# A change to a kernel

A Trainium2 kernel in raw Bass for eight cores. Each change is traced through the code before it is run; then its result is given, and at the end why.

## The inputs

From the reference program:

~~~python
kernel_name = 'mk_seq_postln_d1_jaxref_1024_643cee'
def setup_inputs(seed: int = 0):
    np.random.seed(seed)
    _w = jnp.asarray
    def _L0_attn_setup():
        import jax, jax.numpy as jnp
        import numpy as np
        import math
        NUM_HEADS = 8
        D_HEAD = 128
        DEPTH = 1
        LAMBDA_INIT = 0.8 - 0.6 * math.exp(-0.3 * DEPTH)
        EPS = 1e-05
        key = jax.random.key(seed)
        ks = jax.random.split(key, 10)
        B, N, D = (2, 2048, 1024)
        s = 0.02
        return {'X': jax.random.normal(ks[0], (B, N, D), jnp.float32), 'Wq': jax.random.normal(ks[1], (2 * D_HEAD * NUM_HEADS, D), jnp.float32) * s, 'Wk': jax.random.normal(ks[2], (2 * D_HEAD * NUM_HEADS, D), jnp.float32) * s, 'Wv': jax.random.normal(ks[3], (2 * D_HEAD * NUM_HEADS, D), jnp.float32) * s, 'Wo': jax.random.normal(ks[4], (D, 2 * D_HEAD * NUM_HEADS), jnp.float32) * s, 'lambda_q1': jax.random.normal(ks[5], (NUM_HEADS, D_HEAD), jnp.float32) * 0.1, 'lambda_k1': jax.random.normal(ks[6], (NUM_HEADS, D_HEAD), jnp.float32) * 0.1, 'lambda_q2': jax.random.normal(ks[7], (NUM_HEADS, D_HEAD), jnp.float32) * 0.1, 'lambda_k2': jax.random.normal(ks[8], (NUM_HEADS, D_HEAD), jnp.float32) * 0.1, 'rms_scale': jnp.ones((2 * D_HEAD,), jnp.float32)}
    _L0_attn_in = _L0_attn_setup()
    def _L0_ffn_setup():
        import jax, jax.numpy as jnp
        import numpy as np
        B, S, H = (2, 2048, 1024)
        E, K, F_EXP, F_SHARED = (16, 2, 512, 1024)
        key = jax.random.key(seed)
        ks = jax.random.split(key, 9)
        sc = 1.0 / np.sqrt(H)
        scf = 1.0 / np.sqrt(F_EXP)
        scfs = 1.0 / np.sqrt(F_SHARED)
        return {'x': jax.random.normal(ks[0], (B, S, H), dtype=jnp.float32), 'router_w': jax.random.normal(ks[1], (H, E), dtype=jnp.float32) * sc, 'gate_w': jax.random.normal(ks[2], (E, H, F_EXP), dtype=jnp.float32) * sc, 'up_w': jax.random.normal(ks[3], (E, H, F_EXP), dtype=jnp.float32) * sc, 'down_w': jax.random.normal(ks[4], (E, F_EXP, H), dtype=jnp.float32) * scf, 'shared_gate_w': jax.random.normal(ks[5], (H, F_SHARED), dtype=jnp.float32) * sc, 'shared_up_w': jax.random.normal(ks[6], (H, F_SHARED), dtype=jnp.float32) * sc, 'shared_down_w': jax.random.normal(ks[7], (F_SHARED, H), dtype=jnp.float32) * scfs}
    _L0_ffn_in = _L0_ffn_setup()
    _d = {
        "L0_attn_X": _L0_attn_in["X"],
        "L0_attn_Wq": _L0_attn_in["Wq"],
        "L0_attn_Wk": _L0_attn_in["Wk"],
        "L0_attn_Wv": _L0_attn_in["Wv"],
        "L0_attn_Wo": _L0_attn_in["Wo"],
        "L0_attn_lambda_q1": _L0_attn_in["lambda_q1"],
        "L0_attn_lambda_k1": _L0_attn_in["lambda_k1"],
        "L0_attn_lambda_q2": _L0_attn_in["lambda_q2"],
        "L0_attn_lambda_k2": _L0_attn_in["lambda_k2"],
        "L0_attn_rms_scale": _L0_attn_in["rms_scale"],
        "L0_ffn_router_w": _L0_ffn_in["router_w"],
        "L0_ffn_gate_w": _L0_ffn_in["gate_w"],
        "L0_ffn_up_w": _L0_ffn_in["up_w"],
        "L0_ffn_down_w": _L0_ffn_in["down_w"],
        "L0_ffn_shared_gate_w": _L0_ffn_in["shared_gate_w"],
        "L0_ffn_shared_up_w": _L0_ffn_in["shared_up_w"],
        "L0_ffn_shared_down_w": _L0_ffn_in["shared_down_w"],
    }
    _x0 = _d["L0_attn_X"]
    _d["L0_attn_X"] = jax.random.normal(jax.random.fold_in(jax.random.key(seed), 1), (8, 4096, 1024), dtype=_x0.dtype)
    del _x0
    return _d
~~~

## The kernel

This version passes the check below. Parts that the changes do not touch are left out, as marked.

~~~python
import math
import numpy as np
import concourse.bass as bass
import concourse.mybir as mybir
from concourse.bass_utils import run_bass_kernel_spmd
from contextlib import ExitStack
F32 = mybir.dt.float32
BF16 = mybir.dt.bfloat16
AF = mybir.ActivationFunctionType
ALU = mybir.AluOpType
AX = mybir.AxisListType
T = 4096
D = 1024
H = 8
DV = 256
NE = 16
FE = 512
FS = 1024
SCALE = 1.0 / math.sqrt(128.0)
LAMBDA_INIT = 0.8 - 0.6 * math.exp(-0.3)
EPS = 1e-5
NU = H * 32
fIDENT, fONES, fRMSB, fLAM, fBIG = 0, 128, 256, 512, 640
bIDENT, bONES, bSEL = 0, 128, 256
bBIG = bSEL + 2048
# ... lines 26 to 29 left out
bQ = bBIG
bK = [bBIG + 8192, bBIG + 16384]
bV = [bBIG + 24576, bBIG + 32768]
bE1 = [bBIG + 40960, bBIG + 45056, bBIG + 49152]
bE2 = [bBIG + 53248, bBIG + 57344]
bPT = bBIG + 61440
bOST = bPT + 4096
bOTM = bOST + 1024
fD1 = [fBIG + 1024, fBIG + 1040]
fD2 = [fBIG + 1028, fBIG + 1044]
fDEN = [fBIG + 1056, fBIG + 1056 + 16]
fON = [fBIG + 1100, fBIG + 1100 + 256]
fSQ = fBIG + 1100 + 512
bWO = bBIG
bOB = [bWO + 16384, bWO + 24576]
# ... lines 45 to 56 left out
bCT = bG + 512
bRW = bCT + 1024
bCF = bRW + 128
# ... lines 60 to 68 left out
SEMS = (
    "ld_const", "ld_constg", "ones_set", "su_pe", "su_dve", "su_act",
    "ld_xt", "ld_wq", "ld_wk", "ld_wv", "pj_mm", "pj_ev", "pj_out",
    "ld_q", "ld_k", "ld_v", "s_mm", "exps", "dve_self", "act_self", "dens", "c1_done", "comb",
    "tr_mm", "tr_ev", "pv_mm", "epi", "t2_done", "rinv", "otm", "otr", "ose", "ot_out0", "ot_out1",
# ... lines 74 to 82 left out
def build_program():
    nc = bass.Bass("TRN2", target_bir_lowering=False)
    dt = nc.dram_tensor
    E = {}
# ... lines 87 to 93 left out
        E[n] = dt(n, s, F32, kind="ExternalInput").ap()
    E["self"] = dt("self", [NE, NE * 128], F32, kind="ExternalInput").ap()
    E["YT"] = dt("YT", [D, T], F32, kind="ExternalOutput").ap()
    for n, s, d in (("QTh", [2048, T], BF16), ("KTh", [2048, T], BF16), ("VH", [T, 2048], BF16),
                    ("OT", [2048, T], BF16), ("X1F", [D, T], F32), ("X1B", [D, T], BF16)):
        E[n] = dt(n, s, d, kind="Internal").ap()
    with ExitStack() as ctx:
        c = Ctx()
        c.E = E
        c.AB = ctx.enter_context(nc.sbuf_tensor("AB", [128, 73728], BF16))
        c.AF = ctx.enter_context(nc.sbuf_tensor("AFr", [128, 15488], F32))
        c.S1p = ctx.enter_context(nc.psum_tensor("S1p", [128, 1024], F32))
        c.S2p = ctx.enter_context(nc.psum_tensor("S2p", [128, 1024], F32))
        c.trp = [ctx.enter_context(nc.psum_tensor("trp0", [128, 1024], BF16)),
                 ctx.enter_context(nc.psum_tensor("trp1", [128, 1024], BF16))]
        c.ovp = ctx.enter_context(nc.psum_tensor("ovp", [128, 512], F32))
        c.pob = ctx.enter_context(nc.psum_tensor("pob", [128, 1024], BF16))
        S = Ctx()
        S.ld_const, S.ld_constg, S.ones_set, S.su_pe, S.su_dve, S.su_act = [
            ctx.enter_context(nc.semaphore(n)) for n in SEMS[:6]]
        s = {n: ctx.enter_context(nc.semaphore(n)) for n in SEMS[6:]}
        s.update(ld_const=S.ld_const, ld_constg=S.ld_constg, ones_set=S.ones_set,
                 su_pe=S.su_pe, su_dve=S.su_dve, su_act=S.su_act)
        with nc.Block() as block:
            @block.tensor
            def _(e):
                tensor_setup(e, c, s)
                tensor_proj(e, c, s)
                tensor_attn(e, c, s)
                tensor_wo(e, c, s)
                tensor_ffn(e, c, s)
            @block.scalar
            def _(e):
                scalar_setup(e, c, s)
                scalar_proj(e, c, s)
                scalar_attn(e, c, s)
                scalar_wo(e, c, s)
                scalar_ffn(e, c, s)
            @block.vector
            def _(e):
                vector_setup(e, c, s)
                vector_attn(e, c, s)
                vector_wo(e, c, s)
                vector_ffn(e, c, s)
            @block.gpsimd
            def _(e):
                gpsimd_all(e, c, s)
            @block.sync
            def _(e):
                sync_all(e, c, s)
    return nc
def views(c):
    def ab(off, n, p0=0, np_=128):
        return c.AB[p0:p0 + np_, off:off + n]
    def af(off, n, p0=0, np_=128):
        return c.AF[p0:p0 + np_, off:off + n]
    return ab, af
# ... lines 151 to 153 left out
def tensor_setup(e, c, s):
    ab, af = views(c)
    e.wait_ge(s["ld_const"], 16 * 7)
    e.matmul(c.ovp[:, 0:256], af(fONES, 128, 0, 1), af(fSM, DV, 0, 1), start=True, stop=True).then_inc(s["su_pe"], 1)
    e.wait_ge(s["su_dve"], 7)
    e.transpose(c.ovp[0:1, 256:264], af(fLs + 5, 1, 0, 8), af(fIDENT, 8, 0, 8)).then_inc(s["su_pe"], 1)
    e.wait_ge(s["su_dve"], 8)
    e.matmul(c.ovp[:, 264:272], af(fONES, 128, 0, 1), af(fLs + 6, 8, 0, 1), start=True, stop=True).then_inc(s["su_pe"], 1)
def vector_setup(e, c, s):
    ab, af = views(c)
# ... lines 164 to 180 left out
def scalar_setup(e, c, s):
    ab, af = views(c)
    e.wait_ge(s["su_dve"], 5)
    e.activation(af(fLs + 2, 2, 0, 8), af(fLs, 2, 0, 8), AF.Exp).then_inc(s["su_act"], 1)
def tensor_proj(e, c, s):
    ab, af = views(c)
# ... lines 187 to 207 left out
def scalar_proj(e, c, s):
    ab, af = views(c)
    for g in range(384):
        b = 512 * (g % 2)
        if g < 256:
            row, col, src = g // 8, g % 8, c.S1p
        else:
            row, col, src = 32 + (g - 256) // 4, g % 4, c.S2p
        if col == 0 and row >= 1:
            e.wait_ge(s["pj_out"], 16 * row)
        e.wait_ge(s["pj_mm"], g + 1)
        e.copy(ab(bSTG + 512 * col, 512), src[:, b:b + 512]).then_inc(s["pj_ev"], 1)
def tensor_span(e, c, s, u, j):
    ab, af = views(c)
    h, qt = u // 32, u % 32
    if j == 0 and qt == 0:
        e.wait_ge(s["ld_q"], 16 * (h + 1))
        e.wait_ge(s["ld_k"], 16 * (h + 1))
        e.wait_ge(s["ld_v"], 16 * (h + 1))
    for br in range(2):
        Sp = (c.S1p, c.S2p)[br]
        freed = 8 * u + 2 * j + br - 1
        if freed >= 1:
            e.wait_ge(s["exps"], freed)
        for half in range(2):
            mm = e.matmul(Sp[:, 512 * half:512 * half + 512],
                          ab(bQ + 4096 * br + 128 * qt, 128),
                          ab(bK[h % 2] + 4096 * br + 1024 * j + 512 * half, 512), start=True, stop=True)
        mm.then_inc(s["s_mm"], 1)
def tensor_tr(e, c, s, u, ktg):
    ab, af = views(c)
    if ktg == 0:
        e.wait_ge(s["comb"], u + 1)
    n = 4 * u + ktg
    if n >= 2:
        e.wait_ge(s["tr_ev"], n - 1)
    for i in range(8):
        mm = e.transpose(c.trp[ktg % 2][:, 128 * i:128 * i + 128],
                         ab(bE1[u % 3] + 1024 * ktg + 128 * i, 128), ab(bIDENT, 128))
    mm.then_inc(s["tr_mm"], 1)
def tensor_pv(e, c, s, u, half):
    ab, af = views(c)
    h, sl = u // 32, u % 2
    if half == 0 and u >= 1:
        e.wait_ge(s["epi"], u)
    for kt in range(16 * half, 16 * half + 16):
        if kt % 8 == 0:
            e.wait_ge(s["tr_ev"], 4 * u + kt // 8 + 1)
        mm = e.matmul(c.ovp[:, 256 * sl:256 * sl + 256], ab(bPT + 128 * kt, 128),
                      ab(bV[h % 2] + 256 * kt, 256), start=(kt == 0), stop=(kt == 31))
    if half == 1:
        mm.then_inc(s["pv_mm"], 1)
def tensor_attn(e, c, s):
    ab, af = views(c)
    e.wait_ge(s["su_dve"], 9)
    e.wait_ge(s["ld_constg"], 32)
    e.wait_ge(s["pj_ev"], 384)
    for u in range(NU + 4):
        cur, prv = u < NU, 2 <= u <= NU + 1
        if cur:
            tensor_span(e, c, s, u, 0)
        if u >= 4:
            o = u - 4
            e.wait_ge(s["otm"], o + 1)
            if o % 4 == 0 and o >= 4:
                e.wait_ge(s["ose"], o // 2)
            for ch in range(2):
                mm = e.transpose(c.pob[:, 256 * (o % 4) + 128 * ch:256 * (o % 4) + 128 * ch + 128],
                                 ab(bOTM + 256 * (o % 2) + 128 * ch, 128), ab(bIDENT, 128))
            mm.then_inc(s["otr"], 1)
        if prv:
            tensor_tr(e, c, s, u - 2, 0)
        if cur:
            tensor_span(e, c, s, u, 1)
        if prv:
            tensor_tr(e, c, s, u - 2, 1)
            tensor_tr(e, c, s, u - 2, 2)
        if cur:
            tensor_span(e, c, s, u, 2)
        if prv:
            tensor_tr(e, c, s, u - 2, 3)
            tensor_pv(e, c, s, u - 2, 0)
        if cur:
            tensor_span(e, c, s, u, 3)
        if prv:
            tensor_pv(e, c, s, u - 2, 1)
def scalar_attn(e, c, s):
    ab, af = views(c)
    for u in range(NU + 2):
        if u < NU:
            for j in range(4):
                for br in range(2):
                    e.wait_ge(s["s_mm"], 8 * u + 2 * j + br + 1)
                    if j == 0 and br == 0:
                        if u >= 3:
                            e.wait_ge(s["tr_mm"], 4 * (u - 2))
                        if u >= 2:
                            e.wait_ge(s["dens"], u - 1)
                    if j == 0 and br == 1 and u >= 2:
                        e.wait_ge(s["comb"], u - 1)
                    dst = bE1[u % 3] if br == 0 else bE2[u % 2]
                    den = (fD1, fD2)[br][u % 2] + j
                    e.activation(ab(dst + 1024 * j, 1024), (c.S1p, c.S2p)[br][:, :], AF.Exp, scale=SCALE,
                                 accum_out=af(den, 1)).then_inc(s["exps"], 1)
        if u >= 2:
            o = u - 2
            fo = fDEN[o % 2]
            e.wait_ge(s["t2_done"], o + 1)
            e.activation(af(fo + 8, 1), af(fo + 7, 1), AF.Ln).then_inc(s["act_self"], 1)
            e.wait_ge(s["act_self"], o + 1)
            e.activation(af(fo + 9, 1), af(fo + 8, 1), AF.Exp, scale=-0.5).then_inc(s["rinv"], 1)
def vector_dens(e, c, s, u):
    ab, af = views(c)
    h, sl = u // 32, u % 2
    fo = fDEN[sl]
    base = 5 * u
    e.wait_ge(s["exps"], 8 * u + 8)
    e.tensor_reduce(af(fo, 2), c.AF[:, fD1[sl]:fD1[sl] + 8].rearrange("p (b x) -> p b x", b=2),
                    AX.X, ALU.add).then_inc(s["dve_self"], 1)
    n = vector_self_at(u, 0)
    e.wait_ge(s["dve_self"], n + 1)
    e.reciprocal(af(fo + 4, 2), af(fo, 2)).then_inc(s["dve_self"], 1)
    e.wait_ge(s["dve_self"], n + 2)
    e.tensor_tensor(af(fo + 3, 1), af(fo, 1), af(fo + 5, 1), ALU.mult).then_inc(s["dve_self"], 1)
    e.wait_ge(s["dve_self"], n + 3)
    e.tensor_tensor(af(fo + 6, 1), af(fo + 3, 1), af(fLAM + h, 1), ALU.mult).then_inc(s["dens"], 1)
    e.wait_ge(s["dens"], u + 1)
    e.tensor_scalar(ab(bE2[sl], 4096), ab(bE2[sl], 4096), af(fo + 6, 1), None, ALU.mult).then_inc(s["c1_done"], 1)
def vector_self_at(u, part):
    if part == 0:
        return 3 * u + 2 * max(0, u - 1)
    return 3 * min(NU, u + 2) + 2 * u
def vector_epi(e, c, s, u):
    ab, af = views(c)
    sl = u % 2
    fo, fd = fON[sl], fDEN[sl]
    n = vector_self_at(u, 1)
    e.wait_ge(s["dens"], u + 1)
    e.wait_ge(s["pv_mm"], u + 1)
    e.tensor_scalar(af(fo, 256), c.ovp[:, 256 * sl:256 * sl + 256], af(fd + 4, 1), None, ALU.mult).then_inc(s["epi"], 1)
    e.wait_ge(s["epi"], u + 1)
    e.tensor_tensor(af(fSQ, 256), af(fo, 256), af(fo, 256), ALU.mult).then_inc(s["dve_self"], 1)
    e.wait_ge(s["dve_self"], n + 1)
    e.tensor_scalar(af(fSQ, 256), af(fSQ, 256), 1.0 / DV, EPS, ALU.mult, ALU.add,
                    accum_out=af(fd + 7, 1)).then_inc(s["t2_done"], 1)
    e.wait_ge(s["rinv"], u + 1)
    e.tensor_scalar(af(fo, 256), af(fo, 256), af(fd + 9, 1), None, ALU.mult).then_inc(s["dve_self"], 1)
    e.wait_ge(s["dve_self"], n + 2)
    if u >= 2:
        e.wait_ge(s["otr"], u - 1)
    e.tensor_tensor(ab(bOTM + 256 * sl, 256), af(fo, 256), af(fRMSB, 256), ALU.mult).then_inc(s["otm"], 1)
def vector_trev(e, c, s, u, ktg):
    ab, af = views(c)
    e.wait_ge(s["tr_mm"], 4 * u + ktg + 1)
    if ktg == 0 and u >= 1:
        e.wait_ge(s["pv_mm"], u)
    e.tensor_copy(ab(bPT + 1024 * ktg, 1024), c.trp[ktg % 2][:, :]).then_inc(s["tr_ev"], 1)
def vector_attn(e, c, s):
    ab, af = views(c)
    e.wait_ge(s["su_dve"], 9)
    for u in range(NU + 4):
        prv = 2 <= u <= NU + 1
        if u >= 4 and u % 4 == 3:
            grp = (u - 7) // 4
            e.wait_ge(s["otr"], u - 3)
            for ch in range(2):
                if grp >= 1:
                    e.wait_ge(s["ot_out%d" % ch], 16 * grp)
                e.tensor_copy(c.AB[:, bOST + 512 * ch:bOST + 512 * ch + 512].rearrange("p (q x) -> p q x", q=4),
                              c.pob[:, :].rearrange("p (q x) -> p q x", q=4)[:, :, 128 * ch:128 * ch + 128]
                              ).then_inc(s["ose"], 1)
        if prv:
            for ktg in range(3):
                vector_trev(e, c, s, u - 2, ktg)
        if 1 <= u <= NU:
            vector_dens(e, c, s, u - 1)
        if prv:
            vector_trev(e, c, s, u - 2, 3)
            vector_epi(e, c, s, u - 2)
def tensor_wo(e, c, s):
    ab, af = views(c)
    for n in range(8):
        for m in range(8):
            g = 8 * n + m
            if m == 0:
                e.wait_ge(s["ld_ob%d" % (n % 2)], 16 * (n // 2 + 1))
                if n == 0:
                    e.wait_ge(s["ld_wo"], 16)
            if g >= 2:
                e.wait_ge(s["wo_rev"], g - 1)
            for ec in range(16):
                mm = e.matmul(c.S1p[:, 512 * (m % 2):512 * (m % 2) + 512], ab(bWO + 1024 * ec + 128 * m, 128),
                              ab(bOB[n % 2] + 512 * ec, 512), start=(ec == 0), stop=(ec == 15))
            mm.then_inc(s["wo_mm"], 1)
        if n >= 1:
            e.wait_ge(s["stat"], 3 * n)
        else:
            e.wait_ge(s["ones_set"], 1)
        for k in range(8):
            e.wait_ge(s["r_bf"], 8 * n + k + 1)
            e.matmul(c.S2p[:, 0:512], ab(bONES, 128), ab(bRB + 512 * k, 512), start=(k == 0), stop=(k == 7))
            e.wait_ge(s["r_sq"], 8 * n + k + 1)
            mm = e.matmul(c.S2p[:, 512:1024], ab(bONES, 128), ab(bRSQ + 512 * k, 512), start=(k == 0), stop=(k == 7))
        mm.then_inc(s["st_mm"], 1)
def vector_stats(e, c, s, ps, ft, n, st_mm, stat, var):
    ab, af = views(c)
    e.wait_ge(s[st_mm], n + 1)
    e.tensor_scalar(af(ft, 512), ps[:, 0:512], 1.0 / D, None, ALU.mult).then_inc(s[stat], 1)
    e.tensor_scalar(af(ft + 512, 512), ps[:, 512:1024], 1.0 / D, EPS, ALU.mult, ALU.add).then_inc(s[stat], 1)
    e.wait_ge(s[stat], 3 * n + 2)
    e.tensor_tensor(af(ft + 1024, 512), af(ft, 512), af(ft, 512), ALU.mult).then_inc(s[stat], 1)
    e.wait_ge(s[stat], 3 * n + 3)
    e.tensor_tensor(af(ft + 1024, 512), af(ft + 512, 512), af(ft + 1024, 512), ALU.subtract).then_inc(s[var], 1)
def scalar_rstd(e, c, s, ft, n, var, done):
    ab, af = views(c)
    e.wait_ge(s[var], n + 1)
    e.activation(af(ft + 512, 512), af(ft + 1024, 512), AF.Ln).then_inc(s[done], 1)
    e.wait_ge(s[done], 2 * n + 1)
    e.activation(af(ft + 1024, 512), af(ft + 512, 512), AF.Exp, scale=-0.5).then_inc(s[done], 1)
def vector_wo(e, c, s):
    ab, af = views(c)
# ... lines 429 to 446 left out
    ab, af = views(c)
# ... lines 448 to 460 left out
def tensor_ffn(e, c, s):
    ab, af = views(c)
    for Q in range(4):
# ... lines 464 to 481 left out
        for j in range(8):
            e.wait_ge(s["rt_cfb"], 8 * Q + j + 1)
            if j >= 1:
                e.wait_ge(s["rt_ct"], 8 * Q + j)
            e.transpose(c.trp[0][0:16, 0:128], ab(bCF, 16), ab(bIDENT, 128)).then_inc(s["rt_tr"], 1)
        e.wait_ge(s["ld_sg"], 16 * (Q + 1))
# ... lines 488 to 515 left out
        for ei in range(NE):
            X = 16 * Q + ei
# ... lines 518 to 567 left out
def scalar_ffn(e, c, s):
    ab, af = views(c)
    for Q in range(4):
        for j in range(8):
            J = 8 * Q + j
# ... lines 573 to 579 left out
        for g in range(144):
            G = 144 * Q + g
# ... lines 582 to 597 left out
def vector_ffn(e, c, s):
    ab, af = views(c)
    for Q in range(4):
# ... lines 601 to 605 left out
        for j in range(8):
            J = 8 * Q + j
# ... lines 608 to 626 left out
            e.wait_ge(r, 11 * J + 8)
            e.reduce_max(af(fPRB + 4, 1), af(fPRB + 64, 16), AX.X).then_inc(r, 1)
            e.wait_ge(r, 11 * J + 9)
            e.tensor_scalar(af(fPRB + 48, 16), af(fPRB + 32, 16), af(fPRB + 4, 1), None, ALU.is_ge).then_inc(r, 1)
            e.wait_ge(r, 11 * J + 10)
            e.tensor_tensor(af(fCFT, 16), af(fPRB + 32, 16), af(fPRB + 48, 16), ALU.mult).then_inc(s["rt_cf"], 1)
            e.wait_ge(s["rt_tr"], J + 1)
            e.tensor_copy(ab(bCT + 128 * j, 128, 0, NE), c.trp[0][0:16, 0:128]).then_inc(s["rt_ct"], 1)
            e.wait_ge(s["rt_cfb"], J + 1)
# ... lines 636 to 647 left out
        for ei in range(NE):
            X = 16 * Q + ei
# ... lines 650 to 685 left out
def gpsimd_all(e, c, s):
    ab, af = views(c)
    E = c.E
# ... lines 689 to 694 left out
    e.dma_start(out=ab(bW2, 16384), in_=E["WkT"]).then_inc(s["ld_wk"], 16)
    e.wait_ge(s["pj_mm"], 128)
    e.dma_start(out=ab(bW, 16384), in_=E["WvT"]).then_inc(s["ld_wv"], 16)
    for u in range(NU):
        e.wait_ge(s["c1_done"], u + 1)
        e.wait_ge(s["exps"], 8 * u + 8)
        e.tensor_tensor(ab(bE1[u % 3], 4096), ab(bE1[u % 3], 4096), ab(bE2[u % 2], 4096),
                        ALU.add).then_inc(s["comb"], 1)
    e.wait_ge(s["pv_mm"], NU)
    e.dma_start(out=ab(bWO, 16384), in_=E["WoT"]).then_inc(s["ld_wo"], 16)
    e.wait_ge(s["st_mm"], 8)
# ... lines 706 to 725 left out
def sync_load_k(e, c, s, h):
    kt_r = c.E["KTh"].rearrange("(c p) t -> p c t", p=128)
    vh_r = c.E["VH"].rearrange("(t p) o -> p t o", p=128)
    e.dma_start(out=c.AB[:, bK[h % 2]:bK[h % 2] + 8192].rearrange("p (c t) -> p c t", c=2),
                in_=kt_r[:, 2 * h:2 * h + 2, :]).then_inc(s["ld_k"], 16)
    e.dma_start(out=c.AB[:, bV[h % 2]:bV[h % 2] + 8192].rearrange("p (t o) -> p t o", t=32),
                in_=vh_r[:, :, 256 * h:256 * h + 256]).then_inc(s["ld_v"], 16)
def sync_load_q(e, c, s, h):
    qt_r = c.E["QTh"].rearrange("(c p) t -> p c t", p=128)
    e.dma_start(out=c.AB[:, bQ:bQ + 8192].rearrange("p (c t) -> p c t", c=2),
                in_=qt_r[:, 2 * h:2 * h + 2, :]).then_inc(s["ld_q"], 16)
def sync_all(e, c, s):
    ab, af = views(c)
    E = c.E
# ... lines 740 to 744 left out
    vh_r = E["VH"].rearrange("(t p) o -> p t o", p=128)
    for row in range(64):
        if row < 32:
            e.wait_ge(s["pj_ev"], 8 * (row + 1))
            dst = (E["QTh"], E["KTh"])[row // 16][(row % 16) * 128:(row % 16 + 1) * 128, :]
            e.dma_start(out=dst, in_=ab(bSTG, 4096)).then_inc(s["pj_out"], 16)
        else:
            e.wait_ge(s["pj_ev"], 256 + 4 * (row - 31))
            e.dma_start(out=vh_r[:, row - 32, :], in_=ab(bSTG, 2048)).then_inc(s["pj_out"], 16)
    e.wait_ge(s["pj_mm"], 384)
    e.wait_ge(s["pj_out"], 16 * 64)
    sync_load_q(e, c, s, 0)
    sync_load_k(e, c, s, 0)
    for u in range(NU + 4):
        h, qt = u // 32, u % 32
        if u < NU and qt == 0 and h >= 1:
            e.wait_ge(s["s_mm"], 8 * u)
            sync_load_q(e, c, s, h)
        if u < NU and qt == 2 and h + 1 < H:
            e.wait_ge(s["s_mm"], 8 * 32 * h + 1)
            if h >= 1:
                e.wait_ge(s["pv_mm"], 32 * h)
            sync_load_k(e, c, s, h + 1)
        if u >= 4 and u % 4 == 3:
            o = u - 4
            h, grp = o // 32, (o % 32) // 4
            for ch in range(2):
                e.wait_ge(s["ose"], 2 * (o // 4) + ch + 1)
                e.dma_start(out=E["OT"][h * 256 + ch * 128:h * 256 + ch * 128 + 128, grp * 512:grp * 512 + 512],
                            in_=ab(bOST + 512 * ch, 512)).then_inc(s["ot_out%d" % ch], 16)
    ot_r = E["OT"].rearrange("(c p) t -> p c t", p=128)
# ... lines 776 to 779 left out
    e.wait_ge(s["ot_out0"], 16 * 64)
    e.wait_ge(s["ot_out1"], 16 * 64)
    e.wait_ge(s["pv_mm"], NU)
    e.wait_ge(s["otm"], NU)
    for n in range(8):
        if n >= 2:
            e.wait_ge(s["wo_mm"], 8 * (n - 1))
        e.dma_start(out=c.AB[:, bOB[n % 2]:bOB[n % 2] + 8192].rearrange("p (c t) -> p c t", c=16),
                    in_=ot_r[:, :, 512 * n:512 * n + 512]).then_inc(s["ld_ob%d" % (n % 2)], 16)
# ... lines 789 to 815 left out
def sync_x1(e, c, s, n, x1f_r, x1b_r):
    e.wait_ge(s["x1c"], 16 * (n + 1))
    e.dma_start(out=x1f_r[:, :, 512 * n:512 * n + 512],
                in_=c.AF[:, fX1:fX1 + 4096].rearrange("p (c t) -> p c t", c=8)).then_inc(s["x1f_out"], 16)
    e.wait_ge(s["x1b"], 8 * (n + 1))
    e.dma_start(out=x1b_r[:, :, 512 * n:512 * n + 512],
                in_=c.AB[:, bX1B:bX1B + 4096].rearrange("p (c t) -> p c t", c=8)).then_inc(s["x1b_out"], 16)
def make_sel():
    s = np.zeros((NE, NE * 128), dtype=np.float32)
    for e in range(NE):
        s[e, e * 128:(e + 1) * 128] = 1.0
    return s
def swz(m):
    m = np.asarray(m, dtype=np.float32)
    c = m.shape[0] // 128
    return np.ascontiguousarray(m.reshape(c, 128, m.shape[1]).transpose(1, 0, 2).reshape(128, -1))
# ... lines 832 to 855 left out
def kernel(**inputs):
    nc = build_program()
    in_maps = [make_inputs_for_core(inputs, b) for b in range(8)]
    res = run_bass_kernel_spmd(nc, in_maps, core_ids=list(range(8)))
    out = np.stack([np.asarray(r["YT"]).T for r in res.results], axis=0)
    return np.ascontiguousarray(out).astype(np.float32)
~~~

## The check

Each version is built for the chip and then run in the instruction-level simulator with its race detector on. The run must end, and the outputs must be finite and agree with the reference within bounds. A version can fail by a data race, a semaphore race, a deadlock, NaN or inf, wrong values, a read of memory that it has not written, or a refusal by the build. The simulator fills memory that was never written with NaN and refuses most reads of bytes that still belong to an earlier tile. The race detector takes semaphore waits and drains, with what follows from them, as order. Queue order serves between TensorE's matmuls and transposes, except in the row-tile case below; on another engine it does not order a compute instruction's write after an earlier compute instruction's read, whatever the distance. It also counts as data races, when nothing orders them, two engines on one PSUM bank and 32-partition quadrant, reads included; two matmuls from different row tiles of one tiling mode into one bank and quadrant; and two Pool instructions in which different Q7 cores both read or both write the same 16 partitions, the cores being counted from each operand's start partition. A wait on an engine's compute instruction covers its earlier compute instructions. Most reads of SBUF or PSUM bytes last written under another tensor's name are refused, padding included.

## Change 1, to the kernel above

~~~diff
--- before.py
+++ after.py
@@ -21,25 +21,29 @@
 EPS = 1e-5
 NU = H * 32
 fIDENT, fONES, fRMSB, fLAM, fBIG = 0, 128, 256, 512, 640
+FB = 73728
 bIDENT, bONES, bSEL = 0, 128, 256
 bBIG = bSEL + 2048
 bXTB = bBIG
 bW = bXTB + 32768
 bW2 = bW + 16384
 bSTG = bW2 + 16384
+SPANS = ((0, 1536), (1536, 1536), (3072, 1024))
+PVS = ((0, 6), (6, 12), (12, 18), (18, 24), (24, 28), (28, 32))
 bQ = bBIG
 bK = [bBIG + 8192, bBIG + 16384]
 bV = [bBIG + 24576, bBIG + 32768]
-bE1 = [bBIG + 40960, bBIG + 45056, bBIG + 49152]
-bE2 = [bBIG + 53248, bBIG + 57344]
-bPT = bBIG + 61440
-bOST = bPT + 4096
-bOTM = bOST + 1024
-fD1 = [fBIG + 1024, fBIG + 1040]
-fD2 = [fBIG + 1028, fBIG + 1044]
-fDEN = [fBIG + 1056, fBIG + 1056 + 16]
-fON = [fBIG + 1100, fBIG + 1100 + 256]
-fSQ = fBIG + 1100 + 512
+bE1 = [bBIG + 40960 + 4096 * i for i in range(4)]
+bOST = [bBIG + 57344, bBIG + 57344 + 1024]
+fD = [fBIG + 1024 + 8 * i for i in range(2)]
+fDEN = [fBIG + 1048 + 8 * i for i in range(8)]
+fMS = [fBIG + 1112, fBIG + 1116]
+fLN = fBIG + 1120
+fRS = [fBIG + 1124, fBIG + 1128]
+fON = [fBIG + 1136 + 256 * i for i in range(8)]
+fSQ = fBIG + 1136 + 2048
+bE2 = [FB + 2 * (fSQ + 256) + 4096 * i for i in range(2)]
+bPT = [FB + 2 * (fSQ + 256) + 8192 + 4096 * i for i in range(3)]
 bWO = bBIG
 bOB = [bWO + 16384, bWO + 24576]
 bRB = bWO + 32768
@@ -69,8 +73,8 @@
 SEMS = (
     "ld_const", "ld_constg", "ones_set", "su_pe", "su_dve", "su_act",
     "ld_xt", "ld_wq", "ld_wk", "ld_wv", "pj_mm", "pj_ev", "pj_out",
-    "ld_q", "ld_k", "ld_v", "s_mm", "exps", "dve_self", "act_self", "dens", "c1_done", "comb",
-    "tr_mm", "tr_ev", "pv_mm", "epi", "t2_done", "rinv", "otm", "otr", "ose", "ot_out0", "ot_out1",
+    "ld_q0", "ld_q1", "ld_q2", "ld_q3", "ld_k", "ld_v", "s_mm", "exps", "den_sum", "den_inv", "den_rat", "dens",
+    "c1_done", "comb", "pt0", "pt1", "pt2", "pv_mm", "epi", "sq_done", "ms_done", "ln_done", "rinv", "otm", "ot_out0", "ot_out1",
     "ld_wo", "ld_ob0", "ld_ob1", "ld_xr", "wo_mm", "wo_rev", "r_bf", "r_sq", "st_mm", "stat", "var_done",
     "rstd", "x1c", "x1b", "x1f_out", "x1b_out",
     "ld_rw", "ld_xb", "lg_mm", "lg_ev", "lgt_mm", "lgt_ev", "rt_neg", "rt_exp", "rt_cf", "rt_cfb", "rt_tr", "rt_ct",
@@ -95,19 +99,20 @@
     E["self"] = dt("self", [NE, NE * 128], F32, kind="ExternalInput").ap()
     E["YT"] = dt("YT", [D, T], F32, kind="ExternalOutput").ap()
     for n, s, d in (("QTh", [2048, T], BF16), ("KTh", [2048, T], BF16), ("VH", [T, 2048], BF16),
-                    ("OT", [2048, T], BF16), ("X1F", [D, T], F32), ("X1B", [D, T], BF16)):
+                    ("OTK", [T, 2048], BF16), ("X1F", [D, T], F32), ("X1B", [D, T], BF16)):
         E[n] = dt(n, s, d, kind="Internal").ap()
     with ExitStack() as ctx:
         c = Ctx()
         c.E = E
-        c.AB = ctx.enter_context(nc.sbuf_tensor("AB", [128, 73728], BF16))
-        c.AF = ctx.enter_context(nc.sbuf_tensor("AFr", [128, 15488], F32))
-        c.S1p = ctx.enter_context(nc.psum_tensor("S1p", [128, 1024], F32))
-        c.S2p = ctx.enter_context(nc.psum_tensor("S2p", [128, 1024], F32))
-        c.trp = [ctx.enter_context(nc.psum_tensor("trp0", [128, 1024], BF16)),
-                 ctx.enter_context(nc.psum_tensor("trp1", [128, 1024], BF16))]
-        c.ovp = ctx.enter_context(nc.psum_tensor("ovp", [128, 512], F32))
-        c.pob = ctx.enter_context(nc.psum_tensor("pob", [128, 1024], BF16))
+        c.AB = ctx.enter_context(nc.sbuf_tensor("AB", [128, 104704], BF16))
+        c.AF = c.AB[:, FB:104704].bitcast(F32)
+        c.PS = ctx.enter_context(nc.psum_tensor("PS", [128, 4096], F32))
+        c.S1p = c.PS[:, 0:1024]
+        c.S2p = c.PS[:, 1024:2048]
+        c.trp = c.PS[:, 2048:2560].bitcast(BF16)
+        c.ovp = c.PS[:, 3072:3584]
+        c.SP = [c.PS[:, 0:1536], c.PS[:, 1536:3072]]
+        c.OV = [c.PS[:, 3072:3584], c.PS[:, 3584:4096]]
         S = Ctx()
         S.ld_const, S.ld_constg, S.ones_set, S.su_pe, S.su_dve, S.su_act = [
             ctx.enter_context(nc.semaphore(n)) for n in SEMS[:6]]
@@ -217,173 +222,143 @@
             e.wait_ge(s["pj_out"], 16 * row)
         e.wait_ge(s["pj_mm"], g + 1)
         e.copy(ab(bSTG + 512 * col, 512), src[:, b:b + 512]).then_inc(s["pj_ev"], 1)
-def tensor_span(e, c, s, u, j):
-    ab, af = views(c)
-    h, qt = u // 32, u % 32
-    if j == 0 and qt == 0:
-        e.wait_ge(s["ld_q"], 16 * (h + 1))
-        e.wait_ge(s["ld_k"], 16 * (h + 1))
-        e.wait_ge(s["ld_v"], 16 * (h + 1))
-    for br in range(2):
-        Sp = (c.S1p, c.S2p)[br]
-        freed = 8 * u + 2 * j + br - 1
-        if freed >= 1:
-            e.wait_ge(s["exps"], freed)
-        for half in range(2):
-            mm = e.matmul(Sp[:, 512 * half:512 * half + 512],
-                          ab(bQ + 4096 * br + 128 * qt, 128),
-                          ab(bK[h % 2] + 4096 * br + 1024 * j + 512 * half, 512), start=True, stop=True)
-        mm.then_inc(s["s_mm"], 1)
-def tensor_tr(e, c, s, u, ktg):
-    ab, af = views(c)
-    if ktg == 0:
+def tensor_attn(e, c, s):
+    ab, af = views(c)
+    e.wait_ge(s["su_dve"], 9)
+    e.wait_ge(s["pj_ev"], 384)
+    for u in range(NU + 3):
+        h, qt, v = u // 32, u % 32, u - 3
+        for i in range(6):
+            if u < NU:
+                if i == 0 and qt == 0:
+                    e.wait_ge(s["ld_k"], 16 * (h + 1))
+                    e.wait_ge(s["ld_v"], 16 * (h + 1))
+                if i == 0 and qt % 8 == 0:
+                    e.wait_ge(s["ld_q%d" % (qt // 8)], 16 * (h + 1))
+                if 6 * u + i >= 2:
+                    e.wait_ge(s["exps"], 6 * u + i - 1)
+                k0, kn = SPANS[i // 2]
+                br = i % 2
+                for b in range(kn // 512):
+                    mm = e.matmul(c.SP[br][:, 512 * b:512 * b + 512], ab(bQ + 4096 * br + 128 * qt, 128),
+                                  ab(bK[h % 2] + 4096 * br + k0 + 512 * b, 512), start=True, stop=True)
+                mm.then_inc(s["s_mm"], 1)
+            if v >= 0:
+                if i == 0:
+                    e.wait_ge(s["pt%d" % (v % 3)], 16 * (v // 3 + 1))
+                    if v >= 2:
+                        e.wait_ge(s["epi"], v - 1)
+                for kt in range(*PVS[i]):
+                    mm = e.matmul(c.OV[v % 2][:, 0:256], ab(bPT[v % 3] + 128 * kt, 128),
+                                  ab(bV[(v // 32) % 2] + 256 * kt, 256), start=(kt == 0), stop=(kt == 31))
+                if i == 5:
+                    mm.then_inc(s["pv_mm"], 1)
+def scalar_attn(e, c, s):
+    ab, af = views(c)
+    for u in range(NU + 5):
+        for i in range(6):
+            if u < NU:
+                br, j = i % 2, i // 2
+                k0, kn = SPANS[j]
+                e.wait_ge(s["s_mm"], 6 * u + i + 1)
+                if i == 1 and u >= 2:
+                    e.wait_ge(s["comb"], u - 1)
+                dst = (bE1[u % 4], bE2[u % 2])[br]
+                e.activation(ab(dst + k0, kn), c.SP[br][:, 0:kn], AF.Exp, scale=SCALE,
+                             accum_out=af(fD[u % 2] + 3 * br + j, 1)).then_inc(s["exps"], 1)
+            g = (u - 5) // 4
+            if i == 1 and u >= 5 and (u - 5) % 4 == 3:
+                e.wait_ge(s["ms_done"], g + 1)
+                e.activation(af(fLN, 4), af(fMS[g % 2], 4), AF.Ln).then_inc(s["ln_done"], 1)
+                e.wait_ge(s["ln_done"], g + 1)
+                e.activation(af(fRS[g % 2], 4), af(fLN, 4), AF.Exp, scale=-0.5).then_inc(s["rinv"], 1)
+def vector_comb(e, c, s, u):
+    ab, af = views(c)
+    d = fDEN[u % 8]
+    e.wait_ge(s["exps"], 6 * u + 6)
+    e.tensor_reduce(af(d, 2), c.AF[:, fD[u % 2]:fD[u % 2] + 6].rearrange("p (b x) -> p b x", b=2),
+                    AX.X, ALU.add).then_inc(s["den_sum"], 1)
+    e.wait_ge(s["den_sum"], u + 1)
+    e.reciprocal(af(d + 2, 2), af(d, 2)).then_inc(s["den_inv"], 1)
+    e.wait_ge(s["den_inv"], u + 1)
+    e.tensor_tensor(af(d + 4, 1), af(d, 1), af(d + 3, 1), ALU.mult).then_inc(s["den_rat"], 1)
+    e.wait_ge(s["den_rat"], u + 1)
+    e.tensor_tensor(af(d + 5, 1), af(d + 4, 1), af(fLAM + u // 32, 1), ALU.mult).then_inc(s["dens"], 1)
+    e.wait_ge(s["dens"], u + 1)
+    e.tensor_scalar(ab(bE2[u % 2], 4096), ab(bE2[u % 2], 4096), af(d + 5, 1), None, ALU.mult).then_inc(s["c1_done"], 1)
+    e.wait_ge(s["c1_done"], u + 1)
+    e.tensor_tensor(ab(bE1[u % 4], 4096), ab(bE1[u % 4], 4096), ab(bE2[u % 2], 4096), ALU.add).then_inc(s["comb"], 1)
+def vector_tail(e, c, s, v):
+    ab, af = views(c)
+    g = v // 4
+    e.wait_ge(s["pv_mm"], v + 1)
+    e.tensor_scalar(af(fON[v % 8], 256), c.OV[v % 2][:, 0:256], af(fDEN[v % 8] + 2, 1), None,
+                    ALU.mult).then_inc(s["epi"], 1)
+    e.wait_ge(s["epi"], v + 1)
+    e.scalar_tensor_tensor(af(fSQ, 256), af(fON[v % 8], 256), 1.0 / DV, af(fON[v % 8], 256), ALU.mult, ALU.mult,
+                           accum_out=af(fMS[g % 2] + v % 4, 1)).then_inc(s["sq_done"], 1)
+    if v % 4 == 3:
+        e.wait_ge(s["sq_done"], v + 1)
+        e.tensor_scalar(af(fMS[g % 2], 4), af(fMS[g % 2], 4), EPS, None, ALU.add).then_inc(s["ms_done"], 1)
+def vector_attn(e, c, s):
+    ab, af = views(c)
+    e.wait_ge(s["su_dve"], 9)
+    for u in range(NU + 5):
+        if 1 <= u <= NU:
+            vector_comb(e, c, s, u - 1)
+        if 4 <= u <= NU + 3:
+            vector_tail(e, c, s, u - 4)
+        if u >= 5 and (u - 5) % 4 == 3:
+            g = (u - 5) // 4
+            e.wait_ge(s["rinv"], g + 1)
+            if g >= 2:
+                e.wait_ge(s["ot_out%d" % (g % 2)], 16 * (g // 2))
+            for i in range(4):
+                e.scalar_tensor_tensor(ab(bOST[g % 2] + 256 * i, 256), af(fON[4 * (g % 2) + i], 256),
+                                       af(fRS[g % 2] + i, 1), af(fRMSB, 256), ALU.mult, ALU.mult
+                                       ).then_inc(s["otm"], 1)
+def sync_attn(e, c, s):
+    ab, af = views(c)
+    for u in range(NU):
         e.wait_ge(s["comb"], u + 1)
-    n = 4 * u + ktg
-    if n >= 2:
-        e.wait_ge(s["tr_ev"], n - 1)
-    for i in range(8):
-        mm = e.transpose(c.trp[ktg % 2][:, 128 * i:128 * i + 128],
-                         ab(bE1[u % 3] + 1024 * ktg + 128 * i, 128), ab(bIDENT, 128))
-    mm.then_inc(s["tr_mm"], 1)
-def tensor_pv(e, c, s, u, half):
-    ab, af = views(c)
-    h, sl = u // 32, u % 2
-    if half == 0 and u >= 1:
-        e.wait_ge(s["epi"], u)
-    for kt in range(16 * half, 16 * half + 16):
-        if kt % 8 == 0:
-            e.wait_ge(s["tr_ev"], 4 * u + kt // 8 + 1)
-        mm = e.matmul(c.ovp[:, 256 * sl:256 * sl + 256], ab(bPT + 128 * kt, 128),
-                      ab(bV[h % 2] + 256 * kt, 256), start=(kt == 0), stop=(kt == 31))
-    if half == 1:
-        mm.then_inc(s["pv_mm"], 1)
-def tensor_attn(e, c, s):
-    ab, af = views(c)
-    e.wait_ge(s["su_dve"], 9)
-    e.wait_ge(s["ld_constg"], 32)
-    e.wait_ge(s["pj_ev"], 384)
-    for u in range(NU + 4):
-        cur, prv = u < NU, 2 <= u <= NU + 1
-        if cur:
-            tensor_span(e, c, s, u, 0)
-        if u >= 4:
-            o = u - 4
-            e.wait_ge(s["otm"], o + 1)
-            if o % 4 == 0 and o >= 4:
-                e.wait_ge(s["ose"], o // 2)
-            for ch in range(2):
-                mm = e.transpose(c.pob[:, 256 * (o % 4) + 128 * ch:256 * (o % 4) + 128 * ch + 128],
-                                 ab(bOTM + 256 * (o % 2) + 128 * ch, 128), ab(bIDENT, 128))
-            mm.then_inc(s["otr"], 1)
-        if prv:
-            tensor_tr(e, c, s, u - 2, 0)
-        if cur:
-            tensor_span(e, c, s, u, 1)
-        if prv:
-            tensor_tr(e, c, s, u - 2, 1)
-            tensor_tr(e, c, s, u - 2, 2)
-        if cur:
-            tensor_span(e, c, s, u, 2)
-        if prv:
-            tensor_tr(e, c, s, u - 2, 3)
-            tensor_pv(e, c, s, u - 2, 0)
-        if cur:
-            tensor_span(e, c, s, u, 3)
-        if prv:
-            tensor_pv(e, c, s, u - 2, 1)
-def scalar_attn(e, c, s):
-    ab, af = views(c)
-    for u in range(NU + 2):
-        if u < NU:
-            for j in range(4):
-                for br in range(2):
-                    e.wait_ge(s["s_mm"], 8 * u + 2 * j + br + 1)
-                    if j == 0 and br == 0:
-                        if u >= 3:
-                            e.wait_ge(s["tr_mm"], 4 * (u - 2))
-                        if u >= 2:
-                            e.wait_ge(s["dens"], u - 1)
-                    if j == 0 and br == 1 and u >= 2:
-                        e.wait_ge(s["comb"], u - 1)
-                    dst = bE1[u % 3] if br == 0 else bE2[u % 2]
-                    den = (fD1, fD2)[br][u % 2] + j
-                    e.activation(ab(dst + 1024 * j, 1024), (c.S1p, c.S2p)[br][:, :], AF.Exp, scale=SCALE,
-                                 accum_out=af(den, 1)).then_inc(s["exps"], 1)
-        if u >= 2:
-            o = u - 2
-            fo = fDEN[o % 2]
-            e.wait_ge(s["t2_done"], o + 1)
-            e.activation(af(fo + 8, 1), af(fo + 7, 1), AF.Ln).then_inc(s["act_self"], 1)
-            e.wait_ge(s["act_self"], o + 1)
-            e.activation(af(fo + 9, 1), af(fo + 8, 1), AF.Exp, scale=-0.5).then_inc(s["rinv"], 1)
-def vector_dens(e, c, s, u):
-    ab, af = views(c)
-    h, sl = u // 32, u % 2
-    fo = fDEN[sl]
-    base = 5 * u
-    e.wait_ge(s["exps"], 8 * u + 8)
-    e.tensor_reduce(af(fo, 2), c.AF[:, fD1[sl]:fD1[sl] + 8].rearrange("p (b x) -> p b x", b=2),
-                    AX.X, ALU.add).then_inc(s["dve_self"], 1)
-    n = vector_self_at(u, 0)
-    e.wait_ge(s["dve_self"], n + 1)
-    e.reciprocal(af(fo + 4, 2), af(fo, 2)).then_inc(s["dve_self"], 1)
-    e.wait_ge(s["dve_self"], n + 2)
-    e.tensor_tensor(af(fo + 3, 1), af(fo, 1), af(fo + 5, 1), ALU.mult).then_inc(s["dve_self"], 1)
-    e.wait_ge(s["dve_self"], n + 3)
-    e.tensor_tensor(af(fo + 6, 1), af(fo + 3, 1), af(fLAM + h, 1), ALU.mult).then_inc(s["dens"], 1)
-    e.wait_ge(s["dens"], u + 1)
-    e.tensor_scalar(ab(bE2[sl], 4096), ab(bE2[sl], 4096), af(fo + 6, 1), None, ALU.mult).then_inc(s["c1_done"], 1)
-def vector_self_at(u, part):
-    if part == 0:
-        return 3 * u + 2 * max(0, u - 1)
-    return 3 * min(NU, u + 2) + 2 * u
-def vector_epi(e, c, s, u):
-    ab, af = views(c)
-    sl = u % 2
-    fo, fd = fON[sl], fDEN[sl]
-    n = vector_self_at(u, 1)
-    e.wait_ge(s["dens"], u + 1)
-    e.wait_ge(s["pv_mm"], u + 1)
-    e.tensor_scalar(af(fo, 256), c.ovp[:, 256 * sl:256 * sl + 256], af(fd + 4, 1), None, ALU.mult).then_inc(s["epi"], 1)
-    e.wait_ge(s["epi"], u + 1)
-    e.tensor_tensor(af(fSQ, 256), af(fo, 256), af(fo, 256), ALU.mult).then_inc(s["dve_self"], 1)
-    e.wait_ge(s["dve_self"], n + 1)
-    e.tensor_scalar(af(fSQ, 256), af(fSQ, 256), 1.0 / DV, EPS, ALU.mult, ALU.add,
-                    accum_out=af(fd + 7, 1)).then_inc(s["t2_done"], 1)
-    e.wait_ge(s["rinv"], u + 1)
-    e.tensor_scalar(af(fo, 256), af(fo, 256), af(fd + 9, 1), None, ALU.mult).then_inc(s["dve_self"], 1)
-    e.wait_ge(s["dve_self"], n + 2)
-    if u >= 2:
-        e.wait_ge(s["otr"], u - 1)
-    e.tensor_tensor(ab(bOTM + 256 * sl, 256), af(fo, 256), af(fRMSB, 256), ALU.mult).then_inc(s["otm"], 1)
-def vector_trev(e, c, s, u, ktg):
-    ab, af = views(c)
-    e.wait_ge(s["tr_mm"], 4 * u + ktg + 1)
-    if ktg == 0 and u >= 1:
-        e.wait_ge(s["pv_mm"], u)
-    e.tensor_copy(ab(bPT + 1024 * ktg, 1024), c.trp[ktg % 2][:, :]).then_inc(s["tr_ev"], 1)
-def vector_attn(e, c, s):
-    ab, af = views(c)
-    e.wait_ge(s["su_dve"], 9)
-    for u in range(NU + 4):
-        prv = 2 <= u <= NU + 1
-        if u >= 4 and u % 4 == 3:
-            grp = (u - 7) // 4
-            e.wait_ge(s["otr"], u - 3)
-            for ch in range(2):
-                if grp >= 1:
-                    e.wait_ge(s["ot_out%d" % ch], 16 * grp)
-                e.tensor_copy(c.AB[:, bOST + 512 * ch:bOST + 512 * ch + 512].rearrange("p (q x) -> p q x", q=4),
-                              c.pob[:, :].rearrange("p (q x) -> p q x", q=4)[:, :, 128 * ch:128 * ch + 128]
-                              ).then_inc(s["ose"], 1)
-        if prv:
-            for ktg in range(3):
-                vector_trev(e, c, s, u - 2, ktg)
-        if 1 <= u <= NU:
-            vector_dens(e, c, s, u - 1)
-        if prv:
-            vector_trev(e, c, s, u - 2, 3)
-            vector_epi(e, c, s, u - 2)
+        if u >= 3:
+            e.wait_ge(s["pv_mm"], u - 2)
+        e.dma_start_transpose(out=c.AB[:, bPT[u % 3]:bPT[u % 3] + 4096].rearrange("p (k q) -> p k q", k=32),
+                              in_=ab(bE1[u % 4], 4096)).then_inc(s["pt%d" % (u % 3)], 16)
+def gpsimd_load_q(e, c, s, h, cc):
+    qt_r = c.E["QTh"].rearrange("(c p) t -> p c t", p=128)
+    e.dma_start(out=c.AB[:, bQ:bQ + 8192].rearrange("p (c t) -> p c t", c=2)[:, :, 1024 * cc:1024 * cc + 1024],
+                in_=qt_r[:, 2 * h:2 * h + 2, 1024 * cc:1024 * cc + 1024]).then_inc(s["ld_q%d" % cc], 16)
+def gpsimd_load_kv(e, c, s, h):
+    kt_r = c.E["KTh"].rearrange("(c p) t -> p c t", p=128)
+    vh_r = c.E["VH"].rearrange("(t p) o -> p t o", p=128)
+    e.dma_start(out=c.AB[:, bK[h % 2]:bK[h % 2] + 8192].rearrange("p (c t) -> p c t", c=2),
+                in_=kt_r[:, 2 * h:2 * h + 2, :]).then_inc(s["ld_k"], 16)
+    e.dma_start(out=c.AB[:, bV[h % 2]:bV[h % 2] + 8192].rearrange("p (t o) -> p t o", t=32),
+                in_=vh_r[:, :, 256 * h:256 * h + 256]).then_inc(s["ld_v"], 16)
+def gpsimd_attn(e, c, s):
+    e.wait_ge(s["pj_mm"], 384)
+    e.wait_ge(s["pj_out"], 16 * 64)
+    for cc in range(4):
+        gpsimd_load_q(e, c, s, 0, cc)
+    gpsimd_load_kv(e, c, s, 0)
+    otk_r = c.E["OTK"].rearrange("(n p) o -> p n o", p=128)
+    for u in range(NU + 5):
+        h, qt = u // 32, u % 32
+        if u < NU and qt == 4 and h + 1 < H:
+            e.wait_ge(s["s_mm"], 6 * 32 * h + 1)
+            if h >= 1:
+                e.wait_ge(s["pv_mm"], 32 * h)
+            gpsimd_load_kv(e, c, s, h + 1)
+        if u < NU and qt % 8 == 7 and h + 1 < H:
+            e.wait_ge(s["s_mm"], 6 * (u + 1))
+            gpsimd_load_q(e, c, s, h + 1, qt // 8)
+        if u >= 5 and (u - 5) % 4 == 3:
+            g = (u - 5) // 4
+            e.wait_ge(s["otm"], 4 * (g + 1))
+            e.dma_start(out=otk_r[:, 4 * (g % 8):4 * (g % 8) + 4, 256 * (g // 8):256 * (g // 8) + 256],
+                        in_=c.AB[:, bOST[g % 2]:bOST[g % 2] + 1024].rearrange("p (n o) -> p n o", n=4)
+                        ).then_inc(s["ot_out%d" % (g % 2)], 16)
 def tensor_wo(e, c, s):
     ab, af = views(c)
     for n in range(8):
@@ -483,7 +458,7 @@
             e.wait_ge(s["rt_cfb"], 8 * Q + j + 1)
             if j >= 1:
                 e.wait_ge(s["rt_ct"], 8 * Q + j)
-            e.transpose(c.trp[0][0:16, 0:128], ab(bCF, 16), ab(bIDENT, 128)).then_inc(s["rt_tr"], 1)
+            e.transpose(c.trp[0:16, 0:128], ab(bCF, 16), ab(bIDENT, 128)).then_inc(s["rt_tr"], 1)
         e.wait_ge(s["ld_sg"], 16 * (Q + 1))
         if Q >= 1:
             e.wait_ge(s["stat2"], 3 * 2 * Q)
@@ -631,7 +606,7 @@
             e.wait_ge(r, 11 * J + 10)
             e.tensor_tensor(af(fCFT, 16), af(fPRB + 32, 16), af(fPRB + 48, 16), ALU.mult).then_inc(s["rt_cf"], 1)
             e.wait_ge(s["rt_tr"], J + 1)
-            e.tensor_copy(ab(bCT + 128 * j, 128, 0, NE), c.trp[0][0:16, 0:128]).then_inc(s["rt_ct"], 1)
+            e.tensor_copy(ab(bCT + 128 * j, 128, 0, NE), c.trp[0:16, 0:128]).then_inc(s["rt_ct"], 1)
             e.wait_ge(s["rt_cfb"], J + 1)
             e.nop().then_inc(r, 1)
         for g in range(16):
@@ -695,11 +670,7 @@
     e.dma_start(out=ab(bW2, 16384), in_=E["WkT"]).then_inc(s["ld_wk"], 16)
     e.wait_ge(s["pj_mm"], 128)
     e.dma_start(out=ab(bW, 16384), in_=E["WvT"]).then_inc(s["ld_wv"], 16)
-    for u in range(NU):
-        e.wait_ge(s["c1_done"], u + 1)
-        e.wait_ge(s["exps"], 8 * u + 8)
-        e.tensor_tensor(ab(bE1[u % 3], 4096), ab(bE1[u % 3], 4096), ab(bE2[u % 2], 4096),
-                        ALU.add).then_inc(s["comb"], 1)
+    gpsimd_attn(e, c, s)
     e.wait_ge(s["pv_mm"], NU)
     e.dma_start(out=ab(bWO, 16384), in_=E["WoT"]).then_inc(s["ld_wo"], 16)
     e.wait_ge(s["st_mm"], 8)
@@ -723,17 +694,6 @@
             e.dma_start(out=ab(wb, 4096), in_=E["gw"][ei]).then_inc(s["ld_eg%d" % i], 16)
             e.dma_start(out=ab(wb + 4096, 4096), in_=E["uw"][ei]).then_inc(s["ld_eu%d" % i], 16)
             e.dma_start(out=ab(wb + 8192, 4096), in_=E["dw"][ei]).then_inc(s["ld_ed%d" % i], 16)
-def sync_load_k(e, c, s, h):
-    kt_r = c.E["KTh"].rearrange("(c p) t -> p c t", p=128)
-    vh_r = c.E["VH"].rearrange("(t p) o -> p t o", p=128)
-    e.dma_start(out=c.AB[:, bK[h % 2]:bK[h % 2] + 8192].rearrange("p (c t) -> p c t", c=2),
-                in_=kt_r[:, 2 * h:2 * h + 2, :]).then_inc(s["ld_k"], 16)
-    e.dma_start(out=c.AB[:, bV[h % 2]:bV[h % 2] + 8192].rearrange("p (t o) -> p t o", t=32),
-                in_=vh_r[:, :, 256 * h:256 * h + 256]).then_inc(s["ld_v"], 16)
-def sync_load_q(e, c, s, h):
-    qt_r = c.E["QTh"].rearrange("(c p) t -> p c t", p=128)
-    e.dma_start(out=c.AB[:, bQ:bQ + 8192].rearrange("p (c t) -> p c t", c=2),
-                in_=qt_r[:, 2 * h:2 * h + 2, :]).then_inc(s["ld_q"], 16)
 def sync_all(e, c, s):
     ab, af = views(c)
     E = c.E
@@ -751,41 +711,20 @@
         else:
             e.wait_ge(s["pj_ev"], 256 + 4 * (row - 31))
             e.dma_start(out=vh_r[:, row - 32, :], in_=ab(bSTG, 2048)).then_inc(s["pj_out"], 16)
-    e.wait_ge(s["pj_mm"], 384)
-    e.wait_ge(s["pj_out"], 16 * 64)
-    sync_load_q(e, c, s, 0)
-    sync_load_k(e, c, s, 0)
-    for u in range(NU + 4):
-        h, qt = u // 32, u % 32
-        if u < NU and qt == 0 and h >= 1:
-            e.wait_ge(s["s_mm"], 8 * u)
-            sync_load_q(e, c, s, h)
-        if u < NU and qt == 2 and h + 1 < H:
-            e.wait_ge(s["s_mm"], 8 * 32 * h + 1)
-            if h >= 1:
-                e.wait_ge(s["pv_mm"], 32 * h)
-            sync_load_k(e, c, s, h + 1)
-        if u >= 4 and u % 4 == 3:
-            o = u - 4
-            h, grp = o // 32, (o % 32) // 4
-            for ch in range(2):
-                e.wait_ge(s["ose"], 2 * (o // 4) + ch + 1)
-                e.dma_start(out=E["OT"][h * 256 + ch * 128:h * 256 + ch * 128 + 128, grp * 512:grp * 512 + 512],
-                            in_=ab(bOST + 512 * ch, 512)).then_inc(s["ot_out%d" % ch], 16)
-    ot_r = E["OT"].rearrange("(c p) t -> p c t", p=128)
+    sync_attn(e, c, s)
     xt_r = E["XT"].rearrange("(c p) t -> p c t", p=128)
     x1f_r = E["X1F"].rearrange("(c p) t -> p c t", p=128)
     x1b_r = E["X1B"].rearrange("(c p) t -> p c t", p=128)
     y_r = E["YT"].rearrange("(c p) t -> p c t", p=128)
-    e.wait_ge(s["ot_out0"], 16 * 64)
-    e.wait_ge(s["ot_out1"], 16 * 64)
+    e.wait_ge(s["ot_out0"], 16 * 32)
+    e.wait_ge(s["ot_out1"], 16 * 32)
     e.wait_ge(s["pv_mm"], NU)
     e.wait_ge(s["otm"], NU)
     for n in range(8):
         if n >= 2:
             e.wait_ge(s["wo_mm"], 8 * (n - 1))
-        e.dma_start(out=c.AB[:, bOB[n % 2]:bOB[n % 2] + 8192].rearrange("p (c t) -> p c t", c=16),
-                    in_=ot_r[:, :, 512 * n:512 * n + 512]).then_inc(s["ld_ob%d" % (n % 2)], 16)
+        e.dma_start_transpose(out=c.AB[:, bOB[n % 2]:bOB[n % 2] + 8192].rearrange("p (c t) -> p c t", c=16),
+                              in_=E["OTK"][512 * n:512 * n + 512, :]).then_inc(s["ld_ob%d" % (n % 2)], 16)
         if n >= 1:
             e.wait_ge(s["wo_rev"], 8 * n)
         e.dma_start(out=c.AF[:, fXT:fXT + 4096].rearrange("p (c t) -> p c t", c=8),
~~~

### Trace

1. Hunks in order.
   - Constants: new `FB`, `SPANS`, `PVS`; four `bE1` slots, two `bE2` and three `bPT` slots moved into the fp32 part, two `bOST`, small cells `fD`, `fDEN`, `fMS`, `fLN`, `fRS`, eight `fON`.
   - `SEMS`: `ld_q`, `dve_self`, `act_self`, `tr_*`, `t2_done`, `otr`, `ose` leave; `ld_q0..3`, `den_*`, `pt0..2`, `sq_done`, `ms_done`, `ln_done` enter.
   - `build_program`: `OT` becomes token-major `OTK`; one SBUF tensor `AB` with `c.AF` as a bitcast; one PSUM tensor `PS` with views.
   - Attention: TensorE, ScalarE and VectorE parts rewritten in six groups per unit; sync gets the probability transposes by DMA, gpsimd the loads and output stores.
   - FFN: `c.trp[0]` becomes `c.trp`.
   - gpsimd: the add loop goes to VectorE. sync: old loads go, the final waits become `16 * 32`, and the `bOB` load becomes a transpose.

2. SBUF size. Before: 73728·2 + 15488·4 = 147456 + 61952 = 209408 bytes per partition. After: 104704·2 = 209408. The Trainium skill gives about 208 KiB = 212992 usable, so it fits, with no change in total.

3. Layout. `fSQ` = 640+1136+2048 = 3824, end 4080. `bE2` starts at 73728+8160 = 81888, ends 90080; `bPT` runs 90080 to 102368, under 104704. `fD` cells: fBIG+1024..1029 and 1032..1037; `fDEN` 1048..1109; `fMS` 1112..1119; `fLN` 1120; `fRS` 1124..1131; `fON` 1136..3183. `bE1` ends at bBIG+57344, where `bOST` begins. No overlap. Because bf16 and fp32 uses share the name `AB`, the reuse of bytes by later phases is not a cross-name read.

4. PSUM. `SP[0]` holds banks 0–2, `SP[1]` banks 3–5, `OV` banks 6 and 7; `ovp` is bank 6 and `trp` bank 4. Group n = 6u+i writes `SP[n%2]` after `wait_ge(s["exps"], n - 1)`, which covers group n−2, the last reader. For n=2 it waits for 1; for n=13 it waits for 12. The first groups follow `pj_ev` 384 and `su_dve` 9. For `OV`, v=2 waits `epi` ≥ 1, the reader of v=0. Each matmul is 512 columns, one bank. These are ordered.

5. Does TensorE read `bPT` properly? `pt%d` reaches `16 * (v // 3 + 1)`, one DMA per slot outstanding, because sync waits `pv_mm` ≥ u−2 before reusing slot u%3. At u=3 it waits for PV of unit 0. Full counts are awaited, one semaphore per slot, as the Trainium skill asks. All transposes are issued from sync, hence one stream, 2-byte dtype, into SBUF.

6. Is `bE1[u%4]` free when ScalarE writes it at (u, i=0)? Its last reader is the DMA of u−4. TensorE at trip u−1 waits `pt` for v = u−4, ahead of group 6u in its queue, and ScalarE waits `s_mm` ≥ 6u+1. That chain closes it. `bE2[u%2]` is first written at i=1, behind `wait_ge(s["comb"], u - 1)`, which covers vector_comb(u−2). Closed too.

7. The `fD` cells. ScalarE at every i writes `accum_out=af(fD[u % 2] + 3 * br + j, 1)`. The reader is VectorE's `e.tensor_reduce(af(d, 2), c.AF[:, fD[u % 2]:fD[u % 2] + 6]...)` in vector_comb(u), which waits only `exps` ≥ 6u+6. Does anything hold the i=0 write of unit u until the reduce of unit u−2 has read?
   - The old code had `if u >= 2: e.wait_ge(s["dens"], u - 1)` at j=0, br=0. The new code has only `if i == 1 and u >= 2: e.wait_ge(s["comb"], u - 1)`, one activation later.
   - Trip u=2, i=0: ScalarE waits `s_mm` ≥ 13, then writes fD[0]+0. During u=0 and u=1 it made no wait on VectorE in attention. vector_comb(0) reads fD[0]..fD[0]+5 after `exps` ≥ 6.
   - Through TensorE: group 12 waits `exps` ≥ 11, ScalarE's own work. At u=0,1,2 the PV branch is off (v<0), so no `pt` or `epi` wait stands before group 12. The `ld_q0`, `ld_k` waits are for loads issued before any unit. No edge from the reduce of unit 0 reaches the write.

8. Does a later trip close it by a longer route? At u=20, i=0, ScalarE holds `comb` ≥ 18 from (19, i=1), which covers units 0..17; the reduce in question is unit 18. TensorE before group 120 holds `pt` for v=16 and `epi` ≥ 15, tail 14, at vector trip 18, after comb(17). The `ms_done` wait is on older tails still. The last unit, 255, has the same gap against unit 253. So cell fD[u%2]+0 is written by ScalarE and read by VectorE with no order, on every trip from u=2.

9. The effect in time: the reduce usually happens long before, so the values would probably be right, but the detector counts order from waits and finds none. The write at i=1 and after is behind the `comb` wait, so only the column br=0, j=0 is exposed.

10. Remaining small cells. `fLN` at g is rewritten after `ms_done` g+1, which VectorE gives after waiting `rinv` g; closed. `fRS[g%2]` likewise follows the `otm` reads of g−2. `fON[v%8]` is rewritten after VectorE waits on its own later instructions, such as `den_sum`, which cover the earlier reads. `bOST` waits `ot_out` 16·(g//2).

11. Deadlock. ScalarE u=8, i=1 waits `ms_done` 1, from tail(3) at vector trip 7, needing `pv_mm` 4 from TensorE trip 6; comb(6) there needs exps of unit 6. No cycle. Final `ot_out0/1` counts: 64 groups, 32 each, 16·32. Right.

12. `ld_constg`: its wait left tensor_attn with the bf16 transposes. `bIDENT` is still read by TensorE in tensor_ffn. Whether another line waits for it stands among left-out lines, so nothing is concluded.

13. Other new indices: the `OTK` store covers 4 token tiles × 256 columns per g, and the transposed load reads 512 rows × 2048 columns into 16×512; shapes agree. `c.trp[0:16, 0:128]` lies in bank 4. Other FFN lines are partly left out.

14. Weighing. One fault is certain by the ordering rules: the unordered write of `fD[u%2]` by ScalarE at i=0 against VectorE's `tensor_reduce` of unit u−2, first at u=2. A refusal by the build at one of the transposes or bitcast views is possible but nothing printed points to it. The forecast is a data race.

Verdict before the run: it fails with a data race (chance of passing: 7 in 100).

### Result

The version failed with a data race.

~~~text
RaceCondition: Single-core race (core 0)
WRITE(AB) without proper synchronization with prior op READ(AB) which is DVE instruction #10, but this WRITE is only synchronized with DVE instructions through #9.
Prior Instruction I-43296 : DVE TensorReduce out=[dt.float32@AB_set+38552:[[52352, 128], [1, 2]]] in=[dt.float32@AB_set+38528:[[52352, 128], [3, 2], [1, 3]]] op=AluOpType.add axis=AxisListType.X  update:S[den_sum]++1
Current Instruction I-37238 : ACT Activation out=[dt.bfloat16@AB_set+51456:[[104704, 128], [1, 1536]], dt.float32@AB_set+38528:[[52352, 128], [1, 1]]] in=[dt.float32@PS_set:[[4096, 128], [1, 1536]], 0, 0.08838834764831843, 0] func=ActivationFunctionType.Exp  update:S[exps]++1
~~~

## Trying a fix

Step 7 found this race: DVE #10 is unit 0's TensorReduce, reading from fp32 offset 38528, `fD[0]`; the ACT Exp at 51456, `bE1[2]`, overwrites that cell in unit 2. ScalarE needs `den_sum` at i == 0. Step 12's dropped `ld_constg` wait, a similar omission, also returns.

~~~diff
--- before.py
+++ after.py
@@ -226,4 +226,5 @@
     ab, af = views(c)
     e.wait_ge(s["su_dve"], 9)
+    e.wait_ge(s["ld_constg"], 32)
     e.wait_ge(s["pj_ev"], 384)
     for u in range(NU + 3):
@@ -262,4 +263,6 @@
                 k0, kn = SPANS[j]
                 e.wait_ge(s["s_mm"], 6 * u + i + 1)
+                if i == 0 and u >= 2:
+                    e.wait_ge(s["den_sum"], u - 1)
                 if i == 1 and u >= 2:
                     e.wait_ge(s["comb"], u - 1)
~~~

The reduce of unit u-2 raises `den_sum` to u-1, so the first write of unit u now follows its read. That reduce needs only exps of unit u-2 and older tails, so no cycle arises. The `ld_constg` count is the one the passing version used. The other printed cells have their order. What remains is the shape or meaning of the two DMA transposes and an overlap in left-out lines, which the early race may have hidden. Chance of passing: 77 in 100.

The patched version passed the check.

The pass confirms that the `den_sum` wait cures the race on the `fD` cell; the patched version was not run on a chip. It gives up only overlap of ScalarE's first Exp with a late reduce. Moving the `comb` wait to i == 0 would also do, with more order. "needs only exps of unit u-2 and older tails" omits VectorE's earlier `rinv` and `ot_out` waits. Calling the dropped `ld_constg` wait an omission guessed at left-out lines; its hunk is untested alone.

## Why change 1 failed

The old kernel held this activation with `e.wait_ge(s["dens"], u - 1)` at j = 0, br = 0, and the `dens` count follows the reduce that reads the cells.

The rule, from the checker's description: waits, drains and what follows from them make order. The Trainium skill's architecture page says that engines run independently and unsynced access to the same memory is a real hazard. A late reduce on a chip would read unit 2's partial sum; how often is not run.

The trace in hindsight. The forecast before the run was right. Steps 7 and 8 decided it and hold. Step 4's "Each matmul is 512 columns" is false for the PV matmuls, which write `c.OV[v % 2][:, 0:256]`, 256 columns; each still stays in one bank, so that step's conclusion stands. Step 9's "the values would probably be right" is a guess, not run. Step 12 left `ld_constg` open because of left-out lines; the patched version restores that wait, so its pass does not tell whether the wait was needed. The pass does settle, for the build and the simulator, the refusal feared in step 14.

To carry over. When a rewrite drops or moves a cross-engine wait, check every read and write of each instruction that it used to hold, `accum_out` cells included, against the other engine's last accesses to the same bytes or, in PSUM, to the same bank and 32-partition quadrant, and see that some other chain of waits orders each pair in which one side writes, and in PSUM each pair, reads included.
